# A change to a kernel

A Trainium2 kernel in Tile for eight cores. Each change is traced through the code before it is run; then its result is given, and at the end why.

## The reference

~~~python
import numpy as np
import jax
import jax.numpy as jnp
def _softmax(x, axis=-1):
    return jax.nn.softmax(x, axis=axis)
def _gelu(x):
    return jax.nn.gelu(x, approximate=True)
def _silu(x):
    return jax.nn.silu(x)
def _sigmoid(x):
    return jax.nn.sigmoid(x)
def _layernorm(x, axis=-1, eps=1e-05):
    m = jnp.mean(x, axis=axis, keepdims=True)
    v = jnp.var(x, axis=axis, keepdims=True)
    return (x - m) / jnp.sqrt(v + eps)
def _scatter_add(tgt, idx, src, axis=0):
    return tgt.at[idx].add(src)
def _segment_sum(src, seg, n):
    return jax.ops.segment_sum(src, seg, n)
kernel_name = 'mk_seq_preln_d1_jaxref_r8_70b0e6'
def setup_float32(seed: int=0):
    np.random.seed(seed)
    _w = jnp.asarray
    def _L0_attn_setup():
        import jax, jax.numpy as jnp
        import numpy as np
        B, S, E = (2, 256, 256)
        H = 16
        D = E // H
        def _rope(x):
            s, d = (x.shape[1], x.shape[3])
            pos = jnp.arange(s, dtype=jnp.float32)[:, None]
            theta = jnp.repeat(-jnp.arange(0, d, 2, dtype=jnp.float32) / d, 2)
            theta = jnp.power(10000.0, theta)
            angles = pos * theta[None, :]
            cos = jnp.cos(angles)[None, :, None, :]
            sin = jnp.sin(angles)[None, :, None, :]
            x_shift = jnp.stack((-x[..., 1::2], x[..., ::2]), axis=-1).reshape(x.shape)
            return x * cos + x_shift * sin
        key = jax.random.key(0)
        ks = jax.random.split(key, 9)
        sc = 1.0 / np.sqrt(E)
        return {'x': jax.random.normal(ks[0], (B, S, E), jnp.float32), 'Wq': jax.random.normal(ks[1], (E, E), jnp.float32) * sc, 'bq': jax.random.normal(ks[2], (E,), jnp.float32) * 0.01, 'Wk': jax.random.normal(ks[3], (E, E), jnp.float32) * sc, 'bk': jax.random.normal(ks[4], (E,), jnp.float32) * 0.01, 'Wv': jax.random.normal(ks[5], (E, E), jnp.float32) * sc, 'bv': jax.random.normal(ks[6], (E,), jnp.float32) * 0.01, 'Wo': jax.random.normal(ks[7], (E, E), jnp.float32) * sc, 'bo': jax.random.normal(ks[8], (E,), jnp.float32) * 0.01}
    _L0_attn_in = _L0_attn_setup()
    def _L0_ffn_setup():
        import jax, jax.numpy as jnp
        import numpy as np
        B, S, H, I = (1, 64, 256, 768)
        def _quantized_matmul(x, w, scale):
            wq = w.astype(jnp.float8_e4m3fn).astype(x.dtype)
            y = jnp.einsum('bsi,io->bso', x, wq)
            return y * scale
        key = jax.random.key(0)
        ks = jax.random.split(key, 7)
        return {'x': jax.random.normal(ks[0], (B, S, H), dtype=jnp.float32), 'gate_w': jax.random.normal(ks[1], (H, I), dtype=jnp.float32) * 0.02, 'up_w': jax.random.normal(ks[2], (H, I), dtype=jnp.float32) * 0.02, 'down_w': jax.random.normal(ks[3], (I, H), dtype=jnp.float32) * 0.02, 'gate_scale': jax.random.uniform(ks[4], (I,), dtype=jnp.float32, minval=0.5, maxval=1.5), 'up_scale': jax.random.uniform(ks[5], (I,), dtype=jnp.float32, minval=0.5, maxval=1.5), 'down_scale': jax.random.uniform(ks[6], (H,), dtype=jnp.float32, minval=0.5, maxval=1.5)}
    _L0_ffn_in = _L0_ffn_setup()
    _d = {'L0_attn_x': _L0_attn_in['x'], 'L0_attn_Wq': _L0_attn_in['Wq'], 'L0_attn_bq': _L0_attn_in['bq'], 'L0_attn_Wk': _L0_attn_in['Wk'], 'L0_attn_bk': _L0_attn_in['bk'], 'L0_attn_Wv': _L0_attn_in['Wv'], 'L0_attn_bv': _L0_attn_in['bv'], 'L0_attn_Wo': _L0_attn_in['Wo'], 'L0_attn_bo': _L0_attn_in['bo'], 'L0_ffn_gate_w': _L0_ffn_in['gate_w'], 'L0_ffn_up_w': _L0_ffn_in['up_w'], 'L0_ffn_down_w': _L0_ffn_in['down_w'], 'L0_ffn_gate_scale': _L0_ffn_in['gate_scale'], 'L0_ffn_up_scale': _L0_ffn_in['up_scale'], 'L0_ffn_down_scale': _L0_ffn_in['down_scale']}
    _x0 = _d['L0_attn_x']
    _d['L0_attn_x'] = jax.random.normal(jax.random.fold_in(jax.random.key(0), 1), (1, 1024, 256), dtype=_x0.dtype)
    del _x0
    return _d
def reference_float32(L0_attn_x, L0_attn_Wq, L0_attn_bq, L0_attn_Wk, L0_attn_bk, L0_attn_Wv, L0_attn_bv, L0_attn_Wo, L0_attn_bo, L0_ffn_gate_w, L0_ffn_up_w, L0_ffn_down_w, L0_ffn_gate_scale, L0_ffn_up_scale, L0_ffn_down_scale):
    def _L0_attn_ref(x, Wq, bq, Wk, bk, Wv, bv, Wo, bo):
        import jax, jax.numpy as jnp
        import numpy as np
        B, S, E = (2, 256, 256)
        H = 16
        D = E // H
        def _rope(x):
            s, d = (x.shape[1], x.shape[3])
            pos = jnp.arange(s, dtype=jnp.float32)[:, None]
            theta = jnp.repeat(-jnp.arange(0, d, 2, dtype=jnp.float32) / d, 2)
            theta = jnp.power(10000.0, theta)
            angles = pos * theta[None, :]
            cos = jnp.cos(angles)[None, :, None, :]
            sin = jnp.sin(angles)[None, :, None, :]
            x_shift = jnp.stack((-x[..., 1::2], x[..., ::2]), axis=-1).reshape(x.shape)
            return x * cos + x_shift * sin
        b, s, e = x.shape
        xq = (jnp.einsum('bse,fe->bsf', x, Wq) + bq).reshape(b, s, H, D)
        xk = (jnp.einsum('bse,fe->bsf', x, Wk) + bk).reshape(b, s, H, D)
        xv = (jnp.einsum('bse,fe->bsf', x, Wv) + bv).reshape(b, s, H, D)
        xq = _rope(xq)
        xk = _rope(xk)
        scores = jnp.einsum('bqhd,bkhd->bhqk', xq, xk) / jnp.sqrt(jnp.float32(D))
        causal = jnp.triu(jnp.ones((s, s), bool), k=1)
        scores = jnp.where(causal[None, None], -jnp.inf, scores)
        attn = jax.nn.softmax(scores, axis=-1)
        out = jnp.einsum('bhqk,bkhd->bqhd', attn, xv).reshape(b, s, e)
        return jnp.einsum('bse,fe->bsf', out, Wo) + bo
    def _L0_ffn_ref(x, gate_w, up_w, down_w, gate_scale, up_scale, down_scale):
        import jax, jax.numpy as jnp
        import numpy as np
        B, S, H, I = (1, 64, 256, 768)
        def _quantized_matmul(x, w, scale):
            wq = w.astype(jnp.float8_e4m3fn).astype(x.dtype)
            y = jnp.einsum('bsi,io->bso', x, wq)
            return y * scale
        gate = jax.nn.silu(_quantized_matmul(x, gate_w, gate_scale))
        up = _quantized_matmul(x, up_w, up_scale)
        fuse = gate * up
        return _quantized_matmul(fuse, down_w, down_scale)
    x = L0_attn_x
    x = x + _L0_attn_ref(_layernorm(x, axis=-1), L0_attn_Wq, L0_attn_bq, L0_attn_Wk, L0_attn_bk, L0_attn_Wv, L0_attn_bv, L0_attn_Wo, L0_attn_bo)
    x = x + _L0_ffn_ref(_layernorm(x, axis=-1), L0_ffn_gate_w, L0_ffn_up_w, L0_ffn_down_w, L0_ffn_gate_scale, L0_ffn_up_scale, L0_ffn_down_scale)
    return x
_drawn_inputs = setup_float32
def setup_float32(seed=0):
    import zlib
    import numpy as np
    out = dict(_drawn_inputs(seed))
    spreads = {}
    factors = {'L0_attn_bq': 33.177,
     'L0_attn_bk': 31.291,
     'L0_attn_bv': 5.721,
     'L0_attn_bo': 5.959,
     'L0_ffn_gate_scale': 5.342,
     'L0_ffn_up_scale': 6.194,
     'L0_ffn_down_scale': 6.024}
    for name, (base, spread) in spreads.items():
        noise = np.random.default_rng([zlib.crc32(name.encode()), seed]).standard_normal(out[name].shape)
        drawn = base * np.exp(spread * noise) if base else spread * noise
        out[name] = jnp.asarray(drawn.astype(out[name].dtype))
    for name, factor in factors.items():
        out[name] = (out[name] * factor).astype(out[name].dtype)
    return out
def setup_inputs():
    return {k: jnp.asarray(v).astype(jnp.bfloat16) for k, v in setup_float32(0).items()}
def reference(**inputs):
    out = reference_float32(**{k: v.astype(jnp.float32) for k, v in inputs.items()})
    return jax.tree.map(lambda v: v.astype(jnp.bfloat16), out)
~~~

## The kernel

This version passes the check below.

~~~python
import numpy as np
import ml_dtypes
from contextlib import ExitStack
import concourse.bass as bass
from concourse import mybir
BF = mybir.dt.bfloat16
F32 = mybir.dt.float32
I16 = mybir.dt.int16
ALU = mybir.AluOpType
ACTF = mybir.ActivationFunctionType
NORM2_MAX = 240.0 ** 2
G8 = [list(range(8))]
ALL8 = ("core_a", "core_b", "hbm")
NH, E, FI = 16, 256, 768
def input_shard_spec():
    return {"L0_attn_x": (None, ALL8, None)}
def _const_tables():
    hm = np.zeros((128, 8, 128), np.float32)
    for p in range(128):
        hm[p, p // 16] = 1.0
    d = np.arange(128) % 16
    theta = np.power(10000.0, -(d // 2 * 2).astype(np.float64) / 16.0).astype(np.float32)
    sign = np.where(d % 2 == 0, -1.0, 1.0)
    slot = np.arange(128)
    per = []
    for r in range(8):
        mask = (slot[:, None] <= 8 * np.arange(16)[None, :] + r).astype(np.float64)
        ang = ((128 * r + slot)[None, :].astype(np.float32) * theta[:, None]).astype(np.float64)
        per.append(np.concatenate([np.cos(ang), np.sin(ang) * sign[:, None], mask], axis=1))
    b = lambda a: a.astype(ml_dtypes.bfloat16)
    cen = (np.eye(256) - 1.0 / 256).reshape(2, 128, 256).transpose(1, 0, 2).reshape(128, 512)
    shm = np.where(np.arange(1031)[None, :] - 7 <= 8 * slot[:, None], 0.0, -1e30)
    return b(shm), b(np.concatenate([hm.reshape(128, 1024), cen], axis=1)), b(np.concatenate(per, axis=0))
def kernel(tc, ins, outs):
    nc = tc.nc
    out = outs[0]
    shm_np, hm_np, tab_np = _const_tables()
    shm_d = nc.inline_tensor(shm_np, name="shifted_mask")
    hm_d = nc.inline_tensor(hm_np, name="head_tab")
    tab_d = nc.inline_tensor(tab_np, name="core_tab")
    V, S, P, G, SP = nc.vector, nc.scalar, nc.tensor, nc.gpsimd, nc.sync
    with ExitStack() as st:
        sb = st.enter_context(tc.sbuf_pool(name="sb", bufs=1))
        ps = st.enter_context(tc.psum_pool(name="ps", bufs=1))
        T = lambda shape, dt, name: sb.tile(shape, dt, name=name)
        B = lambda bank, shape, dt, name, off=0: ps.tile(shape, dt, name=name, offset=2048 * bank + off)
        st.enter_context(tc.manual_schedule())
        x_sb = T([128, E], BF, "x_sb"); xq_sb = T([128, E], BF, "xq_sb")
        tab = T([128, 272], BF, "tab"); ident = T([128, 128], BF, "ident"); hmc = T([128, 1536], BF, "hmc")
        hmx = hmc[:, 0:1024].rearrange("p (h q) -> p h q", h=8)
        cen = hmc[:, 1024:1536].rearrange("p (t e) -> p t e", t=2)
        wk = T([128, 2, E], BF, "wk"); wq = T([128, 2, E], BF, "wq")
        wv = T([128, 2, E], BF, "wv"); wo = T([128, 2, E], BF, "wo")
        brow = T([128, 3, E], BF, "brow"); brs = T([128, 2, E], BF, "brs"); borow = T([1, E], BF, "borow"); dsrow = T([1, E], BF, "dsrow"); gsrow = T([1, 2, 128], BF, "gsrow")
        fw = T([128, 768], BF, "fw")
        wt = lambda n: ins[n][:, :].rearrange("(t p) e -> p t e", p=128)
        row = lambda n: ins[n][:].rearrange("(o f) -> o f", o=1)
        V.memset(brow[:], 0.0)
        SP.dma_start(out=x_sb[:], in_=ins["L0_attn_x"][0])
        S.dma_start(out=wq[:], in_=wt("L0_attn_Wq"))
        S.dma_start(out=wk[:], in_=wt("L0_attn_Wk"))
        for i, b in enumerate(("bq", "bk", "bv")):
            G.dma_start(out=brow[0:1, i, :], in_=row("L0_attn_" + b))
        pid = SP.partition_id()
        S.dma_start(out=wv[:], in_=wt("L0_attn_Wv"))
        SP.dma_start(out=tab[:], in_=tab_d[bass.ds(pid * 128, 128), :])
        SP.dma_start(out=hmc[:], in_=hm_d[:, :])
        ti = SP.snap(pid * 3 // 4)
        SP.dma_start(out=fw[:, 0:256].rearrange("p (k c) -> p k c", k=2), in_=wt("L0_ffn_gate_w").rearrange("p k (t c) -> t p k c", t=6)[bass.ds(ti, 1)].rearrange("o p k c -> (o p) k c"))
        SP.dma_start(out=fw[:, 256:512].rearrange("p (k c) -> p k c", k=2), in_=wt("L0_ffn_up_w").rearrange("p k (t c) -> t p k c", t=6)[bass.ds(ti, 1)].rearrange("o p k c -> (o p) k c"))
        SP.dma_start(out=fw[:, 512:768], in_=ins["L0_ffn_down_w"][bass.ds(ti * 128, 128), :])
        SP.dma_start(out=wo[:], in_=wt("L0_attn_Wo"))
        SP.dma_start(out=gsrow[:, 0, :], in_=row("L0_ffn_gate_scale")[:, bass.ds(ti * 128, 128)])
        SP.dma_start(out=gsrow[:, 1, :], in_=row("L0_ffn_up_scale")[:, bass.ds(ti * 128, 128)])
        SP.dma_start(out=dsrow[:], in_=row("L0_ffn_down_scale"))
        SP.dma_start(out=borow[:], in_=row("L0_attn_bo"))
        mask = tab[:, 256:272]
        negm = T([128, 1024], BF, "negm")
        dz = T([128, 512], BF, "dz"); V.memset(dz[:], 0.0)
        mhalf = T([128, 1], F32, "mhalf"); V.memset(mhalf[:], -0.5)
        dum = T([128, 1], F32, "dum")
        S.activation(dum[:], mhalf[:], ACTF.Exp)
        onef = T([128, 128], BF, "onef"); V.memset(onef[:], 1.0)
        ones = onef[0:1, :]
        G.affine_select(out=ident[:], in_=onef[:], compare_op=ALU.is_equal, fill=0.0, base=0, pattern=[[-1, 128]], channel_multiplier=1)
        vp = T([128, NH, 17], BF, "vp")
        V.memset(vp[:, :, 16:17], 1.0)
        Pt = [T([128, 8, 128], BF, "P%d" % R) for R in range(8)]
        V.memset(Pt[4][:, :, 0:64], 0.0)
        V.memset(brs[:], 0.0)
        for R in (1, 2):
            V.memset(Pt[R][:, :, 0:16 * R], 0.0)
        dmy = B(7, [128, 512], F32, "dmy")
        def spin(n, w=512, d=None):
            for _ in range(n):
                P.matmul((d or dmy)[:, 0:w], lhsT=dz[:, 0:128], rhs=dz[:, 0:w], start=True, stop=True)
        def ln_stats(src, nm):
            stt = T([128, 6], F32, nm + "s"); mv = T([128, 2], F32, nm + "mv")
            ve = T([128, 1], F32, nm + "ve"); rs = T([128, 1], F32, nm + "rs")
            V.bn_stats(stt[:], src)
            V.bn_aggr(mv[:], stt[:])
            V.tensor_scalar(ve[:], mv[:, 1:2], 1e-5, None, ALU.add)
            G.tensor_tensor(rs[:], ve[:], mhalf[:], ALU.pow)
            return mv, rs
        def ln_apply(dst, src, st_):
            V.tensor_scalar(dst, src, st_[0][:, 0:1], st_[1][:], ALU.subtract, ALU.mult)
        swp = lambda ap: ap.rearrange("p (i s) -> p i s", s=2)[:, :, ::-1]
        def w_transpose(p, w, t):
            for k in range(2):
                P.transpose(p[:, k, :], w[:, t, k * 128:(k + 1) * 128], ident[:])
        def bias_mm(p, bi, half):
            for s in range(2):
                P.matmul(p[:, s, :], lhsT=(brs if s else brow)[:, bi, half * 128:half * 128 + 128], rhs=onef[:], start=(s == 0), stop=False, skip_group_check=True)
        def proj(p, wT, half):
            for s in range(2):
                for k in range(2):
                    P.matmul(p[:, s, :], lhsT=wT[half][s][:, k, :], rhs=xnT[:, k, :], start=False, stop=(k == 1), skip_group_check=True)
        kg = [T([128, 8, 128], BF, "kg%d" % i) for i in range(2)]
        qg = [T([128, 128], BF, "qg%d" % i) for i in range(2)]
        vg = T([128, 8, NH * 17], BF, "vg")
        wgl = T([128, 8, 768], BF, "wgl")
        ng = T([128, 8, 32], BF, "ng")
        ccm = tc.collective(replica_groups=G8, shared_outs=[xq_sb[:], kg[0][:], qg[0][:], qg[1][:], kg[1][:], vg[:], ng[:], wgl[:]], sems=8)
        cc = ccm.__enter__()
        sems = cc.sems
        waits = []
        def bcast(dst, src, **kw):
            i = len(waits)
            waits.append((sems[i], cc.remote_dma_broadcast_einops(dst, src, remote_sem=sems[i], **kw), dst))
        def acquire(*ids):
            for i in ids:
                cc.wait_inc(waits[i][0], waits[i][1], acquire=[waits[i][2]])
        wTs = {n: [[T([128, 2, 128], BF, "%sT%d%d" % (n, t, s)) for s in range(2)] for t in range(2)] for n in ("wq", "wk")}
        def evac_half(n, t, p):
            S.copy(wTs[n][t][0][:], p[:])
            S.copy(wTs[n][t][1][:].rearrange("p k (i s) -> p k i s", s=2), p[:].rearrange("p k (i s) -> p k i s", s=2)[:, :, :, ::-1])
        spin(5)
        stk = ln_stats(x_sb[:], "lnk")
        xn = T([128, E], BF, "xn"); xnT = T([128, 2, 128], BF, "xnT")
        ln_apply(xn[:], x_sb[:], stk)
        V.tensor_copy(brs[0:1].rearrange("p k (i s) -> p (k i) s", s=2), swp(brow[0:1, 0:2, :].rearrange("p k f -> p (k f)")))
        pwT = [B(i, [128, 2, 128], BF, "pw%d" % i) for i in range(4)]
        wl = (("wq", 0, wq), ("wk", 0, wk), ("wq", 1, wq), ("wk", 1, wk))
        def w_prep(i):
            n, t, w = wl[i]
            w_transpose(pwT[i], w, t)
            evac_half(n, t, pwT[i])
        w_prep(0)
        spin(1, 256)
        w_prep(1)
        w_prep(2)
        pq = [B(4, [128, 2, 128], F32, "pq0"), B(0, [128, 2, 128], F32, "pq1")]
        pk = [B(5, [128, 2, 128], F32, "pk0"), B(1, [128, 2, 128], F32, "pk1")]
        xp = B(6, [128, 2, 128], BF, "xp")
        for k in range(2):
            P.transpose(xp[:, k, :], xn[:, k * 128:(k + 1) * 128], ident[:])
        V.tensor_copy(xnT[:], xp[:])
        bcast(xq_sb[:], x_sb[:], rearrange="R (c S) f -> S (R c) f", sizes={"c": 16, "S": 8})
        for R in (3, 5):
            V.memset(Pt[R][:, :, 0:16 * R], 0.0)
        for R in (7, 6):
            G.memset(Pt[R][:, :, 0:16 * R], 0.0)
        w_prep(3)
        bias_mm(pq[0], 0, 0)
        bias_mm(pk[0], 1, 0)
        kT = [T([128, 128], BF, "kT%d" % i) for i in range(2)]
        qs = [T([128, 8, 16], BF, "qs%d" % i) for i in range(2)]
        t_ = {}
        def rmul(p, nm):
            t_[nm] = T([128, 2, 128], BF, "r" + nm)
            V.tensor_tensor(t_[nm][:], p[:], tab[:, 0:256].rearrange("p (s q) -> p s q", s=2), ALU.mult)
        def radd(dst, nm):
            r = (lambda ap: ap.rearrange("p (c s) -> p c s", s=8)) if nm[0] == "q" else (lambda ap: ap)
            V.tensor_tensor(dst, r(t_[nm][:, 0, :]), r(t_[nm][:, 1, :]), ALU.add)
        A2A = dict(rearrange="R p (S c) -> S p (R c)", sizes={"S": 8, "c": 16})
        qbd = [[T([128, 4, 128], BF, "qbd%d%d" % (i, g)) for g in range(2)] for i in range(2)]
        def expand(half):
            for hg in range(2):
                V.tensor_tensor(qbd[half][hg][:], qg[half][:].unsqueeze(1).broadcast_to([128, 4, 128]), hmx[:, 4 * hg:4 * hg + 4, :], ALU.mult)
        proj(pq[0], wTs["wq"], 0)
        rmul(pq[0], "q0")
        proj(pk[0], wTs["wk"], 0)
        rmul(pk[0], "k0")
        radd(qs[0][:].rearrange("p s c -> p c s"), "q0")
        radd(kT[0][:], "k0")
        bcast(qg[0][:], qs[0][:].rearrange("p s c -> p (s c)"), **A2A)
        bcast(kg[0][:], kT[0][:], repeat="R p f -> S p R f")
        wvT = T([128, 2, E], BF, "wvT"); woT = T([128, 2, E], BF, "woT"); woc = T([128, 2, E], BF, "woc")
        pwv = B(6, [128, 2, 2, 128], BF, "pwv")
        for t in range(2):
            w_transpose(pwv[:, t], wv, t)
        S.copy(wvT[:].rearrange("p k (t f) -> p t k f", t=2), pwv[:])
        bias_mm(pq[1], 0, 1)
        bias_mm(pk[1], 1, 1)
        proj(pq[1], wTs["wq"], 1)
        rmul(pq[1], "q1")
        proj(pk[1], wTs["wk"], 1)
        rmul(pk[1], "k1")
        pv = B(3, [128, E], F32, "pv")
        P.matmul(pv[:], lhsT=onef[:], rhs=brow[:, 2, :], start=True, stop=False)
        for k in range(2):
            P.matmul(pv[:], lhsT=xnT[:, k, :], rhs=wvT[:, k, :], start=False, stop=(k == 1))
        S.copy(vp[:, :, 0:16], pv[:].rearrange("p (h d) -> p h d", d=16))
        bcast(vg[:], vp[:].rearrange("p h d -> p (h d)"), repeat="R p f -> S p R f")
        acquire(1, 2)
        expand(0)
        radd(qs[1][:].rearrange("p s c -> p c s"), "q1")
        radd(kT[1][:], "k1")
        bcast(qg[1][:], qs[1][:].rearrange("p s c -> p (s c)"), **A2A)
        bcast(kg[1][:], kT[1][:], repeat="R p f -> S p R f")
        nrm = T([128, 32], BF, "nrm"); sq = [T([128, 128], BF, "sq%d" % i) for i in range(4)]
        for i, v in enumerate((kT[0][:], kT[1][:], qs[0][:].rearrange("p s c -> p (s c)"), qs[1][:].rearrange("p s c -> p (s c)"))):
            G.tensor_tensor(sq[i][:], v, v, ALU.mult)
        pwo = B(0, [128, 2, 2, 128], BF, "pwo"); pwc = B(1, [128, 2, E], F32, "pwc")
        for t in range(2):
            w_transpose(pwo[:, t], wo, t)
        for k in range(2):
            for t in range(2):
                P.matmul(pwc[:, k, :], lhsT=wo[:, t, k * 128:(k + 1) * 128], rhs=cen[:, t, :], start=(t == 0), stop=(t == 1))
        S.copy(woT[:].rearrange("p k (t f) -> p t k f", t=2), pwo[:])
        S.copy(woc[:], pwc[:])
        pgs = B(5, [128, 385], F32, "pgs")
        scl = T([128, 384], BF, "scl"); usb = T([128, 1], F32, "usb")
        P.matmul(pgs[:, 0:128], lhsT=ones, rhs=gsrow[:, 0, :], start=True, stop=True)
        P.matmul(pgs[:, 128:384], lhsT=ones, rhs=dsrow[:], start=True, stop=True)
        P.matmul(pgs[:, 384:385], lhsT=gsrow[:, 1, :], rhs=ones[:, 0:1], start=True, stop=True)
        V.tensor_copy(scl[:], pgs[:, 0:384])
        V.tensor_copy(usb[:], pgs[:, 384:385])
        acquire(0)
        px = B(7, [128, E], F32, "px")
        sx = T([128, 6], F32, "sx"); mx = T([128, 2], F32, "mx"); xbc = T([128, E], BF, "xbc")
        def x_bo(p):
            P.matmul(p, lhsT=ones, rhs=borow[:], start=True, stop=False)
            P.matmul(p, lhsT=ident[:], rhs=xq_sb[:], start=False, stop=True)
        x_bo(px[:])
        po = [B(6, [128, 8, 17], F32, "po0"), None]
        def po_zero(half):
            P.matmul(po[half][:].rearrange("p h d -> p (h d)"), lhsT=dz[:, 0:128], rhs=dz[:, 0:136], start=True, stop=True)
        fe = T([128, 768], BF, "fe"); fq = T([128, 768], BF, "fq")
        f2 = lambda t: t[:, 0:256].rearrange("p (k c) -> p k c", k=2)
        round_ops = [
            lambda: V.tensor_scalar(fe[:].bitcast(I16), fw[:].bitcast(I16), 0x7F80, None, ALU.bitwise_and),
            lambda: V.tensor_scalar(fe[:], fe[:], 2.0 ** -6, 24.0, ALU.max, ALU.mult),
            lambda: V.tensor_tensor(fw[:], fw[:], fe[:], ALU.add),
            lambda: (G.tensor_tensor(fw[:, 0:256], fw[:, 0:256], fe[:, 0:256], ALU.subtract),
                     G.tensor_tensor(fw[:, 512:768], fw[:, 512:768], fe[:, 512:768], ALU.subtract),
                     G.tensor_tensor(fq[:, 256:512], fw[:, 256:512], fe[:, 256:512], ALU.subtract)),
            lambda: V.tensor_tensor(f2(fq), f2(fw), scl[:, 0:128].unsqueeze(1).broadcast_to([128, 2, 128]), ALU.mult),
            lambda: V.scalar_tensor_tensor(fq[:, 512:768], fw[:, 512:768], usb[:], scl[:, 128:384], ALU.mult, ALU.mult),
        ]
        chunks = [(0, c) for c in ((4,), (0,), (1, 7), (2, 6), (3, 5))] + [(1, c) for c in ((0,), (1, 7), (2, 6), (3, 5), (4,))]
        SLB = (4, 2, 0)
        sviews = {}
        def smm(c):
            half, Rs = chunks[c]
            one = Rs == (4,)
            Sp = B(SLB[c % 3], [128, 2, 256 if one else 512], F32, "S%d" % c)
            off = 0
            views = []
            for R in Rs:
                w = 128 - 16 * R
                for hg in range(2):
                    P.matmul(Sp[:, hg, off:off + 4 * w].rearrange("p (h q) -> p h q", h=4), lhsT=kg[half][:, R, :],
                             rhs=qbd[half][hg][:, :, 16 * R:], start=True, stop=True)
                views.append((R, Sp[:, :, off:off + 4 * w].rearrange("p g (h q) -> p g h q", h=4)))
                off += 4 * w
            sviews[c] = views
        def exps(c):
            for R, v in sviews[c]:
                S.activation(Pt[R][:, :, 16 * R:].rearrange("p (g h) q -> p g h q", g=2), v, ACTF.Exp, scale=0.25)
        def masks(c):
            for R, v in sviews[c]:
                dg = Pt[R][:, :, 16 * R:16 * R + 16]
                V.tensor_tensor(dg, dg, mask.unsqueeze(1).broadcast_to([128, 8, 16]), ALU.mult)
        def scores(c):
            smm(c); exps(c); masks(c)
        def pvs(c):
            half, Rs = chunks[c]
            for R in Rs:
                for h in range(8):
                    P.matmul(po[half][:, h, :], lhsT=Pt[R][:, h, :], rhs=vg[:, R, (half * 8 + h) * 17:(half * 8 + h + 1) * 17],
                             start=False, stop=True, skip_group_check=True)
        oT = T([128, 2, 128], BF, "oT")
        def safe_attention():
            sm = T([128, 1024], F32, "sm"); pb = T([128, 1024], BF, "pb"); pbT = T([128, 8, 128], BF, "pbT")
            rm = T([128, 1], F32, "rm"); nb = T([128, 1], F32, "nb")
            for half in range(2):
                pof = B(3, [128, 8, 17], F32, "pof%d" % half)
                P.matmul(pof[:].rearrange("p h d -> p (h d)"), lhsT=dz[:, 0:128], rhs=dz[:, 0:136], start=True, stop=True)
                for h in range(8):
                    Sf = B(0, [128, 1024], F32, "Sf%d%d" % (half, h))
                    for b in range(2):
                        P.matmul(Sf[:, 512 * b:512 * b + 512], lhsT=qbd[half][h // 4][:, h % 4, :],
                                 rhs=kg[half][:, 4 * b:4 * b + 4, :].rearrange("p r k -> p (r k)"), start=True, stop=True)
                    for b in range(2):
                        V.tensor_tensor(sm[:, 512 * b:512 * b + 512], Sf[:, 512 * b:512 * b + 512], negm[:, 512 * b:512 * b + 512], ALU.add)
                    V.tensor_reduce(rm[:], sm[:], mybir.AxisListType.X, ALU.max)
                    V.tensor_scalar(nb[:], rm[:], -0.25, None, ALU.mult)
                    S.activation(pb[:], sm[:], ACTF.Exp, bias=nb[:], scale=0.25)
                    ptf = B(2, [128, 8, 128], BF, "ptf%d%d" % (half, h))
                    for R in range(8):
                        P.transpose(ptf[:, R, :], pb[:, 128 * R:128 * R + 128], ident[:])
                    V.tensor_copy(pbT[:], ptf[:])
                    for R in range(8):
                        P.matmul(pof[:, h, :], lhsT=pbT[:, R, :], rhs=vg[:, R, (half * 8 + h) * 17:(half * 8 + h + 1) * 17],
                                 start=False, stop=True, skip_group_check=True)
                rd = T([128, 8], F32, "rdf%d" % half); on = T([128, 8, 16], BF, "onf%d" % half)
                V.reciprocal(rd[:], pof[:, :, 16])
                V.tensor_tensor(on[:], pof[:, :, 0:16], rd[:].unsqueeze(2).broadcast_to([128, 8, 16]), ALU.mult)
                opf = B(4, [128, 128], BF, "opf%d" % half)
                P.transpose(opf[:], on[:].rearrange("p h d -> p (h d)"), ident[:])
                V.tensor_copy(oT[:, half, :], opf[:])
            x_bo(pw)
            x1c(xbc, ident[:], first=True)
            for half in range(2):
                P.matmul(pw, lhsT=oT[:, half, :], rhs=woT[:, half, :], start=False, stop=True, skip_group_check=True)
                x1c(woc[:, half], oT[:, half, :], last=half == 1)
        def normalise(half):
            rd = T([128, 8], F32, "rd%d" % half); on = T([128, 8, 16], BF, "on%d" % half)
            V.reciprocal(rd[:], po[half][:, :, 16])
            V.tensor_tensor(on[:], po[half][:, :, 0:16], rd[:].unsqueeze(2).broadcast_to([128, 8, 16]), ALU.mult)
            return on
        def o_transpose(half, on):
            P.transpose(op[half], on[:].rearrange("p h d -> p (h d)"), ident[:])
            V.tensor_copy(oT[:, half, :], op[half])
        scores(0)
        V.bn_stats(sx[:], px[:])
        V.bn_aggr(mx[:], sx[:])
        V.tensor_scalar(xbc[:], px[:], mx[:, 0:1], None, ALU.subtract)
        scores(1)
        po_zero(0)
        round_ops[0]()
        smm(2)
        exps(2)
        smm(3)
        exps(3)
        acquire(3)
        pvs(0)
        pn = B(7, [128, 32], F32, "pn")
        for i in range(4):
            P.matmul(pn[:, 8 * i:8 * i + 8], lhsT=sq[i][:], rhs=hmx[:, :, 0], start=True, stop=True)
        V.tensor_copy(nrm[:], pn[:])
        bcast(ng[:], nrm[:], repeat="R p f -> S p R f")
        V.memset(negm[0:1, 0:1], 0.0)
        SP.dma_start(out=negm[:], in_=shm_d[:, bass.ds(7 - pid, 1024)])
        round_ops[1]()
        masks(2)
        acquire(4)
        expand(1)
        masks(3)
        round_ops[2]()
        acquire(5)
        scores(4)
        pvs(1)
        round_ops[3]()
        acquire(6)
        nm = T([128, 32], BF, "nm"); nmx = T([16, 2], F32, "nmx"); okf = T([16, 1], BF, "okf"); thr = T([16, 1], F32, "thr")
        flag = T([1, 1], mybir.dt.int32, "flag")
        V.memset(thr[:], NORM2_MAX)
        V.tensor_reduce(nm[:], ng[:].rearrange("p r c -> p c r"), mybir.AxisListType.X, ALU.max)
        smm(5)
        exps(5)
        pvs(2)
        ptn = B(7, [16, 2, 128], BF, "ptn")
        for i in range(2):
            P.transpose(ptn[:, i, :], nm[:, 16 * i:16 * i + 16], ident[:])
        V.tensor_reduce(nmx[:], ptn[:], mybir.AxisListType.X, ALU.max)
        masks(5)
        V.scalar_tensor_tensor(okf[:], nmx[:, 0:1], nmx[:, 1:2], thr[:], ALU.mult, ALU.is_le)
        smm(6)
        exps(6)
        pvs(3)
        pfl = B(7, [1, 1], F32, "pfl")
        P.matmul(pfl[:], lhsT=okf[:], rhs=onef[0:16, 0:1], start=True, stop=True)
        round_ops[4]()
        V.tensor_copy(flag[:], pfl[:])
        round_ops[5]()
        bcast(wgl[:], fq[:], repeat="R p f -> S p R f")
        masks(6)
        acquire(7)
        ccm.__exit__(None, None, None)
        yg = T([128, 8, E], BF, "yg")
        cc2 = st.enter_context(tc.collective(replica_groups=G8, shared_outs=[yg[32 * a:32 * a + 32] for a in range(4)], sems=4))
        smm(7)
        exps(7)
        pvs(4)
        on0 = normalise(0)
        po[1] = B(7, [128, 8, 17], F32, "po1")
        po_zero(1)
        masks(7)
        smm(8)
        exps(8)
        t6 = B(6, [128, 512], F32, "t6")
        op = [t6[:, 256:320].bitcast(BF), None]
        pw = t6[:, 0:256]
        pvs(5)
        o_transpose(0, on0)
        masks(8)
        scores(9)
        pc = B(5, [128, 2, 128], F32, "pc")
        pvs(6)
        x_bo(pw)
        def x1c(lhs, rhs, first=False, last=False):
            for k in range(2):
                P.matmul(pc[:, k, :], lhsT=lhs[:, k * 128:k * 128 + 128], rhs=rhs, start=first and k == 0, stop=last, skip_group_check=True)
        x1c(xbc, ident[:], first=True)
        pvs(7)
        P.matmul(pw, lhsT=oT[:, 0, :], rhs=woT[:, 0, :], start=False, stop=True, skip_group_check=True)
        x1c(woc[:, 0], oT[:, 0, :])
        pvs(8)
        pvs(9)
        fl = nc.values_load(flag[:], engines=[mybir.EngineType.PE, mybir.EngineType.Activation, mybir.EngineType.DVE, mybir.EngineType.Pool], min_val=0, max_val=16)
        dmy = B(1, [128, 512], F32, "dmy1")
        op[1] = B(4, [128, 128], BF, "op1")[:]
        spin(2, 512, dmy)
        on1 = normalise(1)
        o_transpose(1, on1)
        spin(1, 512, dmy)
        P.matmul(pw, lhsT=oT[:, 1, :], rhs=woT[:, 1, :], start=False, stop=True, skip_group_check=True)
        x1c(woc[:, 1], oT[:, 1, :], last=True)
        ys = [T([128, E], BF, "y%d" % a) for a in range(4)]
        def ffn(x):
            S.activation(dum[:], mhalf[:], ACTF.Silu)
            spin(1, 512, B(1, [128, 512], F32, "dmy2" + x))
            hT = T([128, 2, 128], BF, "hT" + x)
            S.copy(hT[:], pc[:])
            rs2 = ln_stats(pw, "ln2" + x)[1]
            wsl = (wgl[:, 0:3:2], wgl[:, 3:5], wgl[:, 6:7], wgl[:, 7:8])
            fbank, tbank = (2, 3, 0, 1), (4, 7, 2, 3)
            pgu = []
            for g, w in enumerate(wsl):
                n = w.shape[1]
                pgu.append(B(fbank[g], [128, 2, n, 128], F32, "pgu%d" % g + x))
                for u in range(2):
                    for k in range(2):
                        P.matmul(pgu[g][:, u], lhsT=hT[:, k, :], rhs=w[:, :, u * 256 + k * 128:u * 256 + (k + 1) * 128], start=(k == 0), stop=(k == 1))
            sgs, pfs = [], []
            for g, w in enumerate(wsl):
                n = w.shape[1]
                sg = T([128, n, 128], F32, "sg%d" % g + x); f = T([128, n, 128], BF, "f%d" % g + x)
                S.activation(sg[:], pgu[g][:, 0], ACTF.Silu, scale=rs2[:])
                V.scalar_tensor_tensor(f[:], pgu[g][:, 1], rs2[:], sg[:], ALU.mult, ALU.mult)
                sgs.append(f)
            def f_transpose(g):
                n = wsl[g].shape[1]
                pf = B(tbank[g], [128, n, 128], BF, "pf%d" % g + x); fT = T([128, n, 128], BF, "fT%d" % g + x)
                for t in range(n):
                    P.transpose(pf[:, t, :], sgs[g][:, t, :], ident[:])
                (S.copy if g < 3 else V.tensor_copy)(fT[:], pf[:])
                pfs.append(fT)
            def down(g):
                for t in range(wsl[g].shape[1]):
                    P.matmul(pw, lhsT=pfs[g][:, t, :], rhs=wsl[g][:, t, 512:768], start=False, stop=True, skip_group_check=True)
            f_transpose(0)
            f_transpose(1)
            f_transpose(2)
            down(0)
            f_transpose(3)
            down(1)
            down(2)
            down(3)
            for a in range(4):
                rows = slice(32 * a, 32 * a + 32)
                (S.copy if a % 2 else V.tensor_copy)(ys[a][rows], pw[rows])
        with tc.If(fl < 16, preferred_fallthrough_block=False) as cmp:
            safe_attention()
            ffn("s")
        with cmp.Else():
            ffn("f")
        i2 = []
        for a in range(4):
            rows = slice(32 * a, 32 * a + 32)
            i2.append(cc2.remote_dma_broadcast_einops(yg[rows], ys[a][rows, :], remote_sem=cc2.sems[a], repeat="R p f -> S p R f"))
        for a in range(4):
            rows = slice(32 * a, 32 * a + 32)
            cc2.wait_inc(cc2.sems[a], i2[a], acquire=[yg[rows]])
            SP.dma_start(out=out[0, 256 * a:256 * a + 256, :].rearrange("(j r) e -> j (r e)", r=8), in_=yg[rows].rearrange("p r e -> p (r e)"))
~~~

## The check

Each version is built for the chip and then run in the instruction-level simulator with its race detector on. The run must end, and the outputs must be finite and agree with the reference within bounds. A version can fail by a data race, a semaphore race, a deadlock, NaN or inf, wrong values, a read of memory that it has not written, or a refusal by the build. The simulator fills memory that was never written with NaN and refuses most reads of bytes that still belong to an earlier tile. Tile gives a tile its slot at its first write; tiles of one tag take their slots in the order in which the code first writes them, while other ready work may be reordered; a deadlock over slots is found when the kernel is built.

## Change 1, to the kernel above

~~~diff
--- before.py
+++ after.py
@@ -351,15 +351,18 @@
         round_ops[2]()
         acquire(5)
         scores(4)
+        smm(5)
         pvs(1)
+        smm(6)
+        exps(5)
+        exps(6)
+        smm(7)
         round_ops[3]()
         acquire(6)
         nm = T([128, 32], BF, "nm"); nmx = T([16, 2], F32, "nmx"); okf = T([16, 1], BF, "okf"); thr = T([16, 1], F32, "thr")
         flag = T([1, 1], mybir.dt.int32, "flag")
         V.memset(thr[:], NORM2_MAX)
         V.tensor_reduce(nm[:], ng[:].rearrange("p r c -> p c r"), mybir.AxisListType.X, ALU.max)
-        smm(5)
-        exps(5)
         pvs(2)
         ptn = B(7, [16, 2, 128], BF, "ptn")
         for i in range(2):
@@ -367,8 +370,8 @@
         V.tensor_reduce(nmx[:], ptn[:], mybir.AxisListType.X, ALU.max)
         masks(5)
         V.scalar_tensor_tensor(okf[:], nmx[:, 0:1], nmx[:, 1:2], thr[:], ALU.mult, ALU.is_le)
-        smm(6)
-        exps(6)
+        smm(8)
+        exps(7)
         pvs(3)
         pfl = B(7, [1, 1], F32, "pfl")
         P.matmul(pfl[:], lhsT=okf[:], rhs=onef[0:16, 0:1], start=True, stop=True)
@@ -381,22 +384,21 @@
         ccm.__exit__(None, None, None)
         yg = T([128, 8, E], BF, "yg")
         cc2 = st.enter_context(tc.collective(replica_groups=G8, shared_outs=[yg[32 * a:32 * a + 32] for a in range(4)], sems=4))
-        smm(7)
-        exps(7)
+        smm(9)
+        exps(8)
         pvs(4)
         on0 = normalise(0)
         po[1] = B(7, [128, 8, 17], F32, "po1")
         po_zero(1)
         masks(7)
-        smm(8)
-        exps(8)
+        exps(9)
         t6 = B(6, [128, 512], F32, "t6")
         op = [t6[:, 256:320].bitcast(BF), None]
         pw = t6[:, 0:256]
         pvs(5)
         o_transpose(0, on0)
         masks(8)
-        scores(9)
+        masks(9)
         pc = B(5, [128, 2, 128], F32, "pc")
         pvs(6)
         x_bo(pw)
~~~

### Trace

1. Hunks in order.
 - Hunk 1 adds `smm(5)` before `pvs(1)`, and `smm(6)`, `exps(5)`, `exps(6)`, `smm(7)` after it. `smm(5)` and `exps(5)` leave their place before `pvs(2)`. It touches the S tiles of PSUM banks 0 to 5 and `Pt[0]`, `Pt[1]`, `Pt[7]`.
 - Hunk 2 replaces `smm(6); exps(6)` before `pvs(3)` by `smm(8); exps(7)`, touching `Pt[2]`, `Pt[6]`.
 - Hunk 3 puts `smm(9); exps(8)` before `pvs(4)`, moves `exps(9)` after `masks(7)`, and turns `scores(9)` into `masks(9)`. It touches `Pt[3]`, `Pt[5]`, `Pt[4]`.
 - No semaphore, shape or collective changes.

2. Chunk table from `chunks` and `SLB[c % 3]`.
 - Half 0: c0 = R4 at bank 4; c1 = R0 at 2,3; c2 = R1,7 at 0,1; c3 = R2,6 at 4,5; c4 = R3,5 at 2,3.
 - Half 1: c5 = R0 at 0,1; c6 = R1,7 at 4,5; c7 = R2,6 at 2,3; c8 = R3,5 at 0,1; c9 = R4 at bank 4 only, since `256 if one` gives 2 x 256 x 4 = 2048 bytes.

3. Does an earlier `smm` take a bank whose previous scores are still to be read?
 - `smm(5)` on 0,1 follows `exps(2)`; `smm(6)` on 4,5 follows `exps(3)`.
 - `smm(7)` on 2,3 follows the `exps(4)` inside `scores(4)`.
 - `smm(8)` on 0,1 follows `exps(5)`, now in hunk 1; `smm(9)` on bank 4 follows `exps(6)`.
 - Each last read is written before the reuse, so neither a slot cycle nor a stale read arises here.

4. The later tenants: `pc` at bank 5 comes after `exps(6)`, the last reader there. `dmy1` at bank 1 comes after `exps(8)`. `op[1]` at bank 4 comes after `exps(9)`. `po[0]` and `t6` share bank 6, and `normalise(0)` still precedes the first write into `t6`. Banks 6 and 7 have no new user.

5. Are the half-1 operands present? `smm(5)` to `smm(7)` read `kg[1]` and `qbd[1]`. `acquire(4)` and `expand(1)` come earlier, and `acquire(5)`, the wait for `kg[1]`, stands before `scores(4)`. `waits` is in order xq, qg0, kg0, vg, qg1, kg1, ng, wgl, so index 5 is indeed `kg[1]`.

6. What does `exps` overwrite? `S.activation(Pt[R][:, :, 16 * R:]...` writes `Pt[R]`, and there are only eight such tiles: `Pt = [T([128, 8, 128], BF, "P%d" % R) for R in range(8)]`. Both halves share them. So each half-1 `exps` must come after the half-0 `pvs` for the same R.
 - c5 (R0): `exps(5)` follows `pvs(1)`, which read R0. In order.
 - c6 (R1,7): `exps(6)` is now written before `pvs(2)`. `pvs(2)` is the only use of the half-0 probabilities in `Pt[1]` and `Pt[7]`.

7. Followed through for c6: `exps(2)` and `masks(2)` fill `Pt[1][:, :, 16:]` and `Pt[7][:, :, 112:]` for heads 0 to 7. `exps(6)` then replaces exactly those columns with exponentials for heads 8 to 15. `pvs(2)` with half = 0 multiplies them by `vg[:, R, h*17:(h+1)*17]`, the values of heads 0 to 7, and accumulates into `po[0]`. Moreover `masks(6)` is still later, just before `acquire(7)`, so the diagonal columns are also unmasked and future keys enter.

8. Would this show as a race instead? Tile generates the dependencies from written order: `exps(6)` is written before `pvs(2)`, so the matmul waits for it as an ordinary read after write. The accesses are ordered, merely in the wrong sequence.

9. The same happens again: `exps(7)` (R2,6) stands before `pvs(3)`, and `exps(8)` (R3,5) before `pvs(4)`. `exps(9)` on R4 follows `pvs(0)` by far and does no harm. Of half 0, only R0 and R4 keep their own probabilities.

10. Does half 1 survive? `pvs(5)` to `pvs(9)` come after masks 5 to 9 respectively, with `masks(9)` before `pvs(6)`. Those sums are right.

11. Are the wrong numbers finite and large? The 17th column of `vg` is 1, so the denominator sums the same wrong exponentials; `normalise(0)` divides by a positive number, because R0 contributes to every query. No NaN or inf appears. Heads 0 to 7 however get another head's weights on six of eight key blocks, with causal leakage on the diagonals. Half of the attention output is changed for nearly every query past position 127, and that passes through `woT` and the FFN. The `flag` path depends on `ng` only and does not repair it.

12. Weighing: banks, waits and operands close. The certain fault on every schedule is the overwriting of `Pt[1]`, `Pt[7]`, then `Pt[2]`, `Pt[6]` and `Pt[3]`, `Pt[5]` before half 0 consumes them. The bounds themselves are not printed, but the error is structural rather than rounding. The forecast is a run that ends with finite, wrong outputs.

Verdict before the run: it gives wrong values (chance of passing: 3 in 100).

### Result

The version gave wrong values.

~~~text
AssertionError: relative error 1.153637e-01 > 2e-2
assert 0.11536374240159446 < 0.02
~~~

## Trying a fix

Steps 6, 7 and 9 found it: the message's relative error 1.153637e-01 against 2e-2 comes from `exps(6)`, `exps(7)` and `exps(8)` overwriting shared `Pt` tiles before `pvs(2)`, `pvs(3)` and `pvs(4)`. Each needs to follow its own `pvs`; the early `smm` calls can stay.

~~~diff
--- before.py
+++ after.py
@@ -356,5 +356,4 @@
         smm(6)
         exps(5)
-        exps(6)
         smm(7)
         round_ops[3]()
@@ -365,4 +364,5 @@
         V.tensor_reduce(nm[:], ng[:].rearrange("p r c -> p c r"), mybir.AxisListType.X, ALU.max)
         pvs(2)
+        exps(6)
         ptn = B(7, [16, 2, 128], BF, "ptn")
         for i in range(2):
@@ -372,6 +372,6 @@
         V.scalar_tensor_tensor(okf[:], nmx[:, 0:1], nmx[:, 1:2], thr[:], ALU.mult, ALU.is_le)
         smm(8)
+        pvs(3)
         exps(7)
-        pvs(3)
         pfl = B(7, [1, 1], F32, "pfl")
         P.matmul(pfl[:], lhsT=okf[:], rhs=onef[0:16, 0:1], start=True, stop=True)
@@ -386,6 +386,6 @@
         cc2 = st.enter_context(tc.collective(replica_groups=G8, shared_outs=[yg[32 * a:32 * a + 32] for a in range(4)], sems=4))
         smm(9)
+        pvs(4)
         exps(8)
-        pvs(4)
         on0 = normalise(0)
         po[1] = B(7, [128, 8, 17], F32, "po1")
~~~

Every half-1 `exps` now follows the half-0 `pvs` on the same R and precedes its `masks`. `smm(9)` still follows `exps(6)` on bank 4, and `smm(8)` follows `exps(5)`, so no bank wait points forward. No tile, count or semaphore is added. What remains is a second fault hidden by the wrong values, perhaps in the order of PSUM tenants; steps 3 to 5 leave little room for one. Chance of passing: 95 in 100.

The patched version passed the check.

The run confirms that the moved `exps` cure the wrong values while `smm(5)` to `smm(9)` keep their early places; the patched version was not run on a chip. The patch gives up only the lead of `exps(6)`, `exps(7)` and `exps(8)` over `pvs(2)`, `pvs(3)` and `pvs(4)`. The three moves passed together, and none was tested alone.

## Why change 1 failed

The rule comes from the code: there are eight `Pt[R]` tiles for both halves, so the half-0 `pvs` on an R must be written before the half-1 `exps` on the same R. Before the change the written order protected these lines: `pvs(2)` stood before `exps(6)`, `pvs(3)` before `exps(7)` and `pvs(4)` before `exps(8)`. A chip would compute the same wrong sums, because the program itself asks for them (not run).

The trace in hindsight. The forecast of the trace was right. Steps 6 and 7 decided it, and step 9 correctly extends the fault to R2, R6 and R3, R5 and leaves R4 out. The result agrees with step 8, since wrong values were reported and not a race, and with step 11, finite and beyond the bound. The patched version bears out steps 3 to 5 as well: it passed with the early `smm` calls in place.

To carry over. When scores and exponentials of a later pass are hoisted for overlap, check not only the PSUM banks of the scores but also the SBUF tile the exponentials land in: its last reader from the earlier pass must be written before the new write.
